# Rounding the attention-output tile's SBUF base down to a 512-byte offset, with the scratch-area bound adjusted

A Trainium2 kernel in raw Bass, reviewed for correctness before it was run.

## The reference

~~~python
import numpy as np
import jax
import jax.numpy as jnp
def _softmax(x, axis=-1):
    return jax.nn.softmax(x, axis=axis)
def _gelu(x):
    return jax.nn.gelu(x, approximate=True)
def _silu(x):
    return jax.nn.silu(x)
def _sigmoid(x):
    return jax.nn.sigmoid(x)
def _layernorm(x, axis=-1, eps=1e-05):
    m = jnp.mean(x, axis=axis, keepdims=True)
    v = jnp.var(x, axis=axis, keepdims=True)
    return (x - m) / jnp.sqrt(v + eps)
def _scatter_add(tgt, idx, src, axis=0):
    return tgt.at[idx].add(src)
def _segment_sum(src, seg, n):
    return jax.ops.segment_sum(src, seg, n)
kernel_name = 'mk_gps_d1_gnn_r16_cd2c35'
def setup_inputs(seed: int=0):
    np.random.seed(seed)
    _w = jnp.asarray
    def _rec_inputs():
        import jax
        import jax.numpy as jnp
        _gk = jax.random.key(seed)
        x = -0.0002117 + 1 * jax.random.normal(jax.random.fold_in(_gk, 1), (625, 1024), jnp.float32)
        src = jax.random.randint(jax.random.fold_in(_gk, 2), (20000,), 0, 625, jnp.int32)
        dst = jnp.minimum((625 * jax.random.uniform(jax.random.fold_in(_gk, 3), (20000,)) ** 2.0).astype(jnp.int32), 9999)
        _o = jnp.argsort(dst, stable=True)
        src = src[_o]
        dst = dst[_o]
        return (x, src, dst)
    x, src, dst = _rec_inputs()
    def _L0_gnn_setup():
        import jax, jax.numpy as jnp
        import numpy as np
        N_NODES = 25000
        N_EDGES = 25000
        D = 1024
        def _sage_layer(h, edge_src, edge_dst, deg_inv, W_self, W_neigh, b):
            msg = h[edge_src]
            agg = jax.ops.segment_sum(msg, edge_dst, num_segments=h.shape[0])
            mean = agg * deg_inv[:, None]
            return h @ W_self + mean @ W_neigh + b
        key = jax.random.key(seed)
        ks = jax.random.split(key, 8)
        s = 1.0 / np.sqrt(D)
        return {'x': jax.random.normal(ks[0], (N_NODES, D), dtype=jnp.float32), 'edge_src': jax.random.randint(ks[1], (N_EDGES,), 0, N_NODES, dtype=jnp.int32), 'edge_dst': jax.random.randint(ks[2], (N_EDGES,), 0, N_NODES, dtype=jnp.int32), 'W_self0': jax.random.normal(ks[3], (D, D), dtype=jnp.float32) * s, 'W_neigh0': jax.random.normal(ks[4], (D, D), dtype=jnp.float32) * s, 'b0': jnp.zeros((D,), dtype=jnp.float32), 'W_self1': jax.random.normal(ks[5], (D, D), dtype=jnp.float32) * s, 'W_neigh1': jax.random.normal(ks[6], (D, D), dtype=jnp.float32) * s, 'b1': jnp.zeros((D,), dtype=jnp.float32)}
    _L0_gnn_all = _L0_gnn_setup()
    _L0_gnn_in = {k: v for k, v in _L0_gnn_all.items() if k in ('W_self0', 'W_neigh0', 'b0', 'W_self1', 'W_neigh1', 'b1')}
    del _L0_gnn_all
    def _L0_mix_setup():
        import jax, jax.numpy as jnp
        import numpy as np
        B, T, DIM, H, DH = (4, 256, 1024, 16, 64)
        key = jax.random.key(seed)
        ks = jax.random.split(key, 6)
        s = lambda fan_in: 1.0 / np.sqrt(fan_in)
        x = jax.random.normal(ks[0], (B, T, DIM), dtype=jnp.float32)
        Wq = jax.random.uniform(ks[1], (DIM, H * DH), jnp.float32, -s(DIM), s(DIM))
        Wk = jax.random.uniform(ks[2], (DIM, H * DH), jnp.float32, -s(DIM), s(DIM))
        Wv = jax.random.uniform(ks[3], (DIM, H * DH), jnp.float32, -s(DIM), s(DIM))
        Wo = jax.random.uniform(ks[4], (H * DH, DIM), jnp.float32, -s(H * DH), s(H * DH))
        bo = jax.random.uniform(ks[5], (DIM,), jnp.float32, -s(H * DH), s(H * DH))
        return {'x': x, 'Wq': Wq, 'Wk': Wk, 'Wv': Wv, 'Wo': Wo, 'bo': bo}
    _L0_mix_all = _L0_mix_setup()
    _L0_mix_in = {k: v for k, v in _L0_mix_all.items() if k in ('Wq', 'Wk', 'Wv', 'Wo', 'bo')}
    del _L0_mix_all
    def _L0_ffn_setup():
        import jax, jax.numpy as jnp
        import numpy as np
        D = 1024
        F = 1024
        E = 8
        K = 2
        B, T = (2, 128)
        def _moe_forward(x, router_w, w1, w2, shared_gate_up, shared_down, shared_gate_w):
            b, t, d = x.shape
            xf = x.reshape(-1, d)
            n = xf.shape[0]
            logits = xf @ router_w
            probs = jax.nn.softmax(logits, axis=-1)
            topw, topi = jax.lax.top_k(probs, K)
            combine = jnp.zeros((n, E), dtype=probs.dtype).at[jnp.arange(n)[:, None], topi].add(topw)
            h = jax.nn.silu(jnp.einsum('nd,edf->nef', xf, w1))
            ye = jnp.einsum('nef,efd->ned', h, w2)
            routed = jnp.einsum('ne,ned->nd', combine, ye)
            gu = xf @ shared_gate_up
            gate, up = (gu[:, :F], gu[:, F:])
            shared = jax.nn.silu(gate) * up @ shared_down
            shared = jax.nn.sigmoid(xf @ shared_gate_w) * shared
            return (routed + shared).reshape(b, t, d)
        key = jax.random.key(seed)
        ks = jax.random.split(key, 7)
        std = 0.02
        x = jax.random.normal(ks[0], (B, T, D), dtype=jnp.float32)
        router_w = jax.random.normal(ks[1], (D, E), dtype=jnp.float32) * std
        w1 = jax.random.normal(ks[2], (E, D, F), dtype=jnp.float32) * std
        w2 = jax.random.normal(ks[3], (E, F, D), dtype=jnp.float32) * std
        shared_gate_up = jax.random.normal(ks[4], (D, 2 * F), dtype=jnp.float32) * std
        shared_down = jax.random.normal(ks[5], (F, D), dtype=jnp.float32) * std
        shared_gate_w = jax.random.normal(ks[6], (D, 1), dtype=jnp.float32) * std
        return {'x': x, 'router_w': router_w, 'w1': w1, 'w2': w2, 'shared_gate_up': shared_gate_up, 'shared_down': shared_down, 'shared_gate_w': shared_gate_w}
    _L0_ffn_all = _L0_ffn_setup()
    _L0_ffn_in = {k: v for k, v in _L0_ffn_all.items() if k in ('router_w', 'w1', 'w2', 'shared_gate_up', 'shared_down', 'shared_gate_w')}
    del _L0_ffn_all
    return {'x': x, 'src': src, 'dst': dst, 'L0_gnn_W_self0': _L0_gnn_in['W_self0'], 'L0_gnn_W_neigh0': _L0_gnn_in['W_neigh0'], 'L0_gnn_b0': _L0_gnn_in['b0'], 'L0_gnn_W_self1': _L0_gnn_in['W_self1'], 'L0_gnn_W_neigh1': _L0_gnn_in['W_neigh1'], 'L0_gnn_b1': _L0_gnn_in['b1'], 'L0_mix_Wq': _L0_mix_in['Wq'], 'L0_mix_Wk': _L0_mix_in['Wk'], 'L0_mix_Wv': _L0_mix_in['Wv'], 'L0_mix_Wo': _L0_mix_in['Wo'], 'L0_mix_bo': _L0_mix_in['bo'], 'L0_ffn_router_w': _L0_ffn_in['router_w'], 'L0_ffn_w1': _L0_ffn_in['w1'], 'L0_ffn_w2': _L0_ffn_in['w2'], 'L0_ffn_shared_gate_up': _L0_ffn_in['shared_gate_up'], 'L0_ffn_shared_down': _L0_ffn_in['shared_down'], 'L0_ffn_shared_gate_w': _L0_ffn_in['shared_gate_w']}
def reference(x, src, dst, L0_gnn_W_self0, L0_gnn_W_neigh0, L0_gnn_b0, L0_gnn_W_self1, L0_gnn_W_neigh1, L0_gnn_b1, L0_mix_Wq, L0_mix_Wk, L0_mix_Wv, L0_mix_Wo, L0_mix_bo, L0_ffn_router_w, L0_ffn_w1, L0_ffn_w2, L0_ffn_shared_gate_up, L0_ffn_shared_down, L0_ffn_shared_gate_w):
    import jax
    import jax.numpy as jnp
    def _L0_gnn_ref(x, edge_src, edge_dst, W_self0, W_neigh0, b0, W_self1, W_neigh1, b1):
        import jax, jax.numpy as jnp
        import numpy as np
        N_NODES = 25000
        N_EDGES = 25000
        D = 1024
        def _sage_layer(h, edge_src, edge_dst, deg_inv, W_self, W_neigh, b):
            msg = h[edge_src]
            agg = jax.ops.segment_sum(msg, edge_dst, num_segments=h.shape[0])
            mean = agg * deg_inv[:, None]
            return h @ W_self + mean @ W_neigh + b
        N = x.shape[0]
        deg = jax.ops.segment_sum(jnp.ones_like(edge_dst, dtype=x.dtype), edge_dst, num_segments=N)
        deg_inv = 1.0 / jnp.maximum(deg, 1.0)
        h = jax.nn.relu(_sage_layer(x, edge_src, edge_dst, deg_inv, W_self0, W_neigh0, b0))
        out = _sage_layer(h, edge_src, edge_dst, deg_inv, W_self1, W_neigh1, b1)
        return out
    def _L0_mix_ref(x, Wq, Wk, Wv, Wo, bo):
        import jax, jax.numpy as jnp
        import numpy as np
        B, T, DIM, H, DH = (4, 256, 1024, 16, 64)
        b, t, _ = x.shape
        to_heads = lambda y: y.reshape(b, t, H, DH).transpose(0, 2, 1, 3)
        q = to_heads(x @ Wq)
        k = to_heads(x @ Wk)
        v = to_heads(x @ Wv)
        q = jax.nn.softmax(q, axis=-1) * DH ** (-0.5)
        k = jax.nn.softmax(k, axis=-2)
        context = jnp.einsum('bhnd,bhne->bhde', k, v)
        attn = jnp.einsum('bhnd,bhde->bhne', q, context)
        attn = attn.transpose(0, 2, 1, 3).reshape(b, t, H * DH)
        return attn @ Wo + bo
    def _L0_ffn_ref(x, router_w, w1, w2, shared_gate_up, shared_down, shared_gate_w):
        import jax, jax.numpy as jnp
        import numpy as np
        D = 1024
        F = 1024
        E = 8
        K = 2
        B, T = (2, 128)
        def _moe_forward(x, router_w, w1, w2, shared_gate_up, shared_down, shared_gate_w):
            b, t, d = x.shape
            xf = x.reshape(-1, d)
            n = xf.shape[0]
            logits = xf @ router_w
            probs = jax.nn.softmax(logits, axis=-1)
            topw, topi = jax.lax.top_k(probs, K)
            combine = jnp.zeros((n, E), dtype=probs.dtype).at[jnp.arange(n)[:, None], topi].add(topw)
            h = jax.nn.silu(jnp.einsum('nd,edf->nef', xf, w1))
            ye = jnp.einsum('nef,efd->ned', h, w2)
            routed = jnp.einsum('ne,ned->nd', combine, ye)
            gu = xf @ shared_gate_up
            gate, up = (gu[:, :F], gu[:, F:])
            shared = jax.nn.silu(gate) * up @ shared_down
            shared = jax.nn.sigmoid(xf @ shared_gate_w) * shared
            return (routed + shared).reshape(b, t, d)
        return _moe_forward(x, router_w, w1, w2, shared_gate_up, shared_down, shared_gate_w)
    xn = _layernorm(x, axis=-1)
    x = x + _L0_gnn_ref(xn, src, dst, L0_gnn_W_self0, L0_gnn_W_neigh0, L0_gnn_b0, L0_gnn_W_self1, L0_gnn_W_neigh1, L0_gnn_b1) + _L0_mix_ref(xn[None], L0_mix_Wq, L0_mix_Wk, L0_mix_Wv, L0_mix_Wo, L0_mix_bo)[0]
    x = x + _L0_ffn_ref(_layernorm(x, axis=-1)[None], L0_ffn_router_w, L0_ffn_w1, L0_ffn_w2, L0_ffn_shared_gate_up, L0_ffn_shared_down, L0_ffn_shared_gate_w)[0]
    return x
_drawn_inputs = setup_inputs
def setup_inputs(seed=0):
    import zlib
    import numpy as np
    out = dict(_drawn_inputs(seed))
    spreads = {'L0_gnn_b0': (0.0, 0.1), 'L0_gnn_b1': (0.0, 0.1)}
    factors = {'L0_mix_Wq': 8.0,
     'L0_mix_Wk': 8.0,
     'L0_mix_Wv': 8.0,
     'L0_mix_Wo': 8.0,
     'L0_mix_bo': 3.876,
     'L0_ffn_shared_gate_w': 3.059}
    for name, (base, spread) in spreads.items():
        noise = np.random.default_rng([zlib.crc32(name.encode()), seed]).standard_normal(out[name].shape)
        drawn = base * np.exp(spread * noise) if base else spread * noise
        out[name] = jnp.asarray(drawn.astype(out[name].dtype))
    for name, factor in factors.items():
        out[name] = (out[name] * factor).astype(out[name].dtype)
    return out
~~~

## The kernel before

This version passed the check below.

Parts that the change does not touch are left out, as marked.

~~~python
import concourse.bass as bass
from concourse import mybir
from contextlib import ExitStack
def gps_layer(nc, x, src, dst, w_self0, w_neigh0, b0, w_self1, w_neigh1, b1,
              wq, wk, wv, wo, bo, router_w, w1, w2, gate_up, down, gate_w, out):
    f32, f32r, f16, b16 = mybir.dt.float32, mybir.dt.float32r, mybir.dt.float16, mybir.dt.bfloat16
    i32, u32 = mybir.dt.int32, mybir.dt.uint32
    ALU, ACT, AX = mybir.AluOpType, mybir.ActivationFunctionType, mybir.AxisListType
    N, D = x.shape
    E = src.shape[0]
    T = 128
    NT = -(-N // T)
    LAST = N - (NT - 1) * T
    EVEN = LAST // 16 * 16
    R = lambda i: T if i < NT - 1 else LAST
    KF = D // 128
    HW = D // 2
    HK = KF // 2
    TP, TQ = 628, 640
    TH = TP // 2
    LASTH = N - TH
    DH = 64
    HH = HW // DH
    X = router_w.shape[1]
    XP = X + 2
    B, BS = 224, 224
    BROWS = (128, B - 128)
    BC = len(BROWS)
    CAPS = (208, 208, 152, 152, 152, 128, 128)
    ORDER = (1, 7, 2, 6, 3, 4, 5)
    FIXED = len(ORDER)
    assert sorted(ORDER) == list(range(1, X)) and len(CAPS) == FIXED and max(CAPS) <= B
    CAP = [CAPS[r - 1] for r in ORDER]
    ROWS_OF = [(128, c - 128) if c > 128 else (c,) for c in CAP] + [BROWS]
    TILE_AT = [sum(len(rows) for rows in ROWS_OF[:q]) for q in range(FIXED + 1)]
    FIRST_ROW = [sum(CAP[:q]) for q in range(FIXED + 1)]
    STATIC = FIRST_ROW[FIXED]
    by_cap = sorted(CAPS)
    MAXB = 1 + max(m + (2 * N - sum(by_cap[:m - 1]) - m) // B for m in range(1, X + 1))
    SLOTS = STATIC + MAXB * B
    SLOTC = -(-SLOTS // 112)
    ZEROED = [(r, min(T, SLOTS - r)) for r in range(STATIC, SLOTS, T)]
    EVENC = E // 128
    NC = -(-E // 128)
    EDGES = E - EVENC * 128
    QUARTERS = 4
    TD = TP // QUARTERS
    BINS = QUARTERS * NT
    GE = 256
    PER = 2
    CG = GE // 128
    GC = PER * CG
    NP = -(-NC // 16) * 16
    NG = -(-((E + BINS * (GE - 1)) // GE) // PER) * PER
    CU = NG // PER
    LC = CU * GC
    PU = KF
    PC = -(-NC // PU)
    GBUF, IL = 3, 2
    GSH = 8
    CODE = 64
    EPS = 1e-5
    EXACT = 4096
    SPARE = E // (EXACT + 1)
    SEL0 = T - 32
    SELN = -(-(LAST + SPARE - SEL0) // 8) * 8
    RX = lambda i: T if i < NT - 1 else LAST + SPARE
    assert (NT - 1) * T + LAST == N and EDGES == 32 and TD * QUARTERS == TP and CODE + TD < 255 and GE == 1 << GSH and LC <= 256
    assert CG == IL and BINS == 20
    halves = lambda m: [m[:, h * HW:(h + 1) * HW].rearrange("(k p) n -> p k n", p=128) for h in range(2)]
    gate, up = gate_up[:, 0:D], gate_up[:, D:2 * D]
    V, K, Q, O = halves(wv), halves(wk), halves(wq), halves(wo)
    N0, S0, N1, S1 = halves(w_neigh0), halves(w_self0), halves(w_neigh1), halves(w_self1)
    G, U, Dn = halves(gate), halves(up), halves(down)
    STREAM = [V[0], V[1], K[0], K[1], Q[0], Q[1], O[0], O[1], N0[0], N0[1], S0[0], S0[1],
              N1[0], S1[0], N1[1], S1[1], G[0], U[0], G[1], U[1], Dn[0]]
    (J_V, J_K, J_Q, J_O, J_L0, J_L1, J_GU, J_D, J_X) = (0, 2, 4, 6, 8, 12, 16, 20, 21)
    w1v = w1.rearrange("e (k p) n -> p e k n", p=128)
    w2v = w2.rearrange("e (k p) n -> p e k n", p=128)
    RING = 4
    WARM = (11, 10)
    units = [("xt", 0)]
    for i in range(NT):
        units += [("v", 0, i)] + ([("xt", i + 1)] if i + 1 < NT else [])
    units += [("v", 1, 0), ("v", 1, 1), ("rank",)] + [("v", 1, i) for i in range(2, NT)]
    KLAG = QLAG = 2
    Q_SPLITS = {0: (5, 0), 1: (5, 1), NT + 1: (6, 0), NT + 2: (6, 1)}
    BEHIND_QT = {2 * NT - 2: [0], 2 * NT - 1: [1], 2 * NT: [2], 2 * NT + 1: [3, 4]}
    for m in range(KF + KLAG - 1):
        units += ([("k", m)] if m < KF else []) + ([("kt", m - KLAG)] if m >= KLAG else []) + ([("perm", m - 1)] if m else [])
    Q_COUNTS = {m: [m] for m in range(2 * NT - QLAG)}
    IN_Q = len(Q_COUNTS)
    BEHIND_Q = {0: [("kt", KF - 1), ("ctx", 0)], 1: [("ctx", 1)]}
    for m in range(2 * NT + QLAG):
        if m < 2 * NT:
            units += [("q", m)] + BEHIND_Q.get(m, [])
        if m >= QLAG:
            units += [("qt", m - QLAG)]
        units += [("cnt", u) for u in Q_COUNTS.get(m, [])]
        units += [("at", i) for i in BEHIND_QT.get(m, [])]
    mains = [(name, h, i) for name in ("o", "g0") for h in range(2) for i in range(NT)]
    SPLIT_AT = {1: 0, 2: 1}
    behind = {key: 2 for key in mains}
    behind[("o", 0, NT - 2)] += CU - IN_Q - 2 * len(mains)
    assert behind[("o", 0, NT - 2)] in (1, 2, 3)
    mixed, u = [], IN_Q
    for m, key in enumerate(mains):
        mixed.append(key)
        for _ in range(behind[key]):
            mixed.append(("cnt", u))
            u += 1
    assert u == CU
    units += mixed
    counts_behind = {key: [k[1] for k in mixed[n + 1:mixed.index(mains[m + 1]) if m + 1 < len(mains) else None]]
                     for m, key in enumerate(mains) for n in [mixed.index(key)]}
    chunks_of = lambda u: range(u * PC, min((u + 1) * PC, NC))
    next_job = lambda key: (J_O if key[0] == "o" else J_L0) + key[1] + 1
    units += [("hs", 0), ("hs", 1), ("deg",), ("hs", 2), ("over",), ("hs", 3), ("sel", 0), ("sel", 1), ("sel", 2)]
    units += [("h", n) for n in range(HK)]
    for n in range(HK, KF):
        units += [("hs", n), ("h", n)]
    for h in range(2):
        units += [("g1", h, i) for i in range(NT)]
        for i in range(NT):
            units += [("x1", h, i)] + ([("sel", 3 + h)] if i == 0 else []) + ([("x2t", i - 1)] if h and i else [])
    GEARLY = 2
    units += [("gt", 0), ("lg",), ("gt", 1), ("x2t", NT - 1), ("lt",)]
    for h in range(2):
        units += [("gt", h * HK + n) for n in range(HK) if h or n >= GEARLY] + ([("pos",)] if h == 0 else [])
        units += [("up", h * HK + n) for n in range(HK)]
    xe_units = lambda q: [("xe", q, s, f) for s in range(len(ROWS_OF[q])) for f in range(2)]
    y_units = lambda q: [("y", q, h, s) for h in range(2) for s in range(len(ROWS_OF[q]))]
    ONE = [len(rows) == 1 for rows in ROWS_OF]
    TURNED = [len(rows) == 2 and sum(rows) <= 160 for rows in ROWS_OF]
    assert not TURNED[FIXED]
    he_units = lambda q: [("hu", q, h) for h in range(2)] if ONE[q] else [("he", q, n) for n in range(KF // 2)]
    def between(q, following):
        if ONE[q]:
            return [("ht", q, 0)] + following[:2] + [("ht", q, 1)] + following[2:] + y_units(q)
        if TURNED[q]:
            yf, y = [("yf", q, n) for n in range(KF // 2)], y_units(q)
            return following[:2] + yf[:3] + y[:2] + yf[3:] + following[2:] + y[2:]
        return following[:2] + y_units(q)[:1] + following[2:] + y_units(q)[1:]
    units += [("sd", 0, 0)] + xe_units(0)
    units += [("sd", 0, i) for i in range(1, NT)]
    for q in range(FIXED):
        units += he_units(q) + between(q, xe_units(q + 1))
    U0 = len(units)
    place = {key: n for n, key in enumerate(units)}
    LOOP = FIXED
    AGAIN = FIXED + 1
    ROWS_OF.append(BROWS)
    block_units = he_units(LOOP) + between(LOOP, xe_units(AGAIN))
    BU = len(block_units) // RING
    assert BU * RING == len(block_units)
    place.update({key: U0 + n for n, key in enumerate(block_units)})
    place.update({("sd", 1, i): U0 + i for i in range(NT)})
    slot = lambda key: place[key] % RING
    use = lambda key: place[key] // RING
    last_unit = {J_V: ("v", 0, NT - 1), J_V + 1: ("v", 1, NT - 1), J_GU: ("gt", HK - 1), J_GU + 1: ("up", HK - 1),
                 J_GU + 2: ("gt", KF - 1), J_GU + 3: ("up", KF - 1), J_D: ("sd", 0, NT - 1)}
    for h in range(2):
        last_unit.update({J_K + h: ("k", (h + 1) * HK - 1), J_Q + h: ("q", (h + 1) * NT - 1), J_O + h: ("o", h, NT - 1),
                          J_L0 + h: ("g0", h, NT - 1), J_L0 + 2 + h: ("hs", (h + 1) * HK - 1),
                          J_L1 + 2 * h: ("g1", h, NT - 1), J_L1 + 2 * h + 1: ("x1", h, NT - 1)})
        last_unit.update({J_X + 4 * q + h: ("hu", q, h) if ONE[q] else ("he", q, (h + 1) * HK // 2 - 1) for q in range(LOOP + 1)})
        last_unit.update({J_X + 4 * q + 2 + h: ("yf", q, 2 * h + 1) if TURNED[q] and (q, h) != (LOOP - 1, 1) else ("y", q, h, len(ROWS_OF[q]) - 1)
                          for q in range(LOOP + 1)})
    J_LOOP = J_X + 4 * FIXED
    assert J_D == J_X - 1 and place[last_unit[J_LOOP - 1]] == U0 - 1
    PARTS = 4
    PK = KF // PARTS
    parts = lambda job: 2 if job < J_X else PARTS
    count_at = lambda job, s: 2 * job + s + 1 if job < J_X else 2 * J_X + PARTS * (job - J_X) + s + 1
    attn_d = nc.dram_tensor("attn_out", (N, D), f32, kind="Internal").ap()
    xn2_d = nc.dram_tensor("xn2_rows", (N, D), f32, kind="Internal").ap()
    slot_d = nc.dram_tensor("token_of_slot", (112 * SLOTC, 1), u32, kind="Internal").ap()
    y_d = nc.dram_tensor("expert_rows", (SLOTS, D), f32, kind="Internal").ap()
    y_b = y_d[STATIC:SLOTS, :].rearrange("(j r) f -> r j f", r=B)
    block_rows = lambda s: slice(s * 128, s * 128 + BROWS[s])
    y_block = lambda j, s, f0, f1: y_b[block_rows(s), bass.ds(j, 1), f0:f1].rearrange("p c f -> p (c f)")
    tile = lambda i: slice(i * T, i * T + R(i))
    FULL = (NT - 1) * T
    def in_pieces(t, a):
        return [(t[:, 0:NT - 1, :], a[0:FULL, :].rearrange("(i p) f -> p i f", p=T)),
                (t[0:EVEN, NT - 1, :], a[FULL:FULL + EVEN, :]),
                (t[EVEN:LAST, NT - 1, :], a[FULL + EVEN:N, :])]
    def row_pieces(i):
        return [(0, T)] if i < NT - 1 else [(0, EVEN), (EVEN, LAST)]
    PIECES = 3
    ctx = ExitStack()
    with ctx:
        sem = lambda name: ctx.enter_context(nc.semaphore(name))
        BASE = (nc.sbuf_base + 31) // 32 * 32
        def at(name, offset, shape, dt):
            return nc.alloc_sbuf_tensor_at(name, shape, dt, offset=BASE + offset)
        HALF = KF * HW * 4
        o_w = 0
        o_raw = o_w + 4 * HALF
        R1 = o_raw + HALF
        R1S = 2 * NT * D * 4
        R2 = R1 + R1S
        PAIR = 2 * KF * TQ * 4
        assert NT * 128 == TQ
        RC = R2 + PAIR
        CS = (NT * TP * 4 + 31) // 32 * 32
        RCS = 2 * CS
        RG = RC + RCS
        RGS = NT * D * 4
        o_misc = RG + RGS
        w_hi = [at(f"w_hi{b}", o_w + 2 * b * HALF, [128, KF, HW], f32r) for b in range(2)]
        w_lo = [at(f"w_lo{b}", o_w + (2 * b + 1) * HALF, [128, KF, HW], f32r) for b in range(2)]
        w_raw = [at(f"w_raw{b}", o_raw + b * HALF // 2, [128, HK, HW], f32) for b in range(2)]
        xt_hi = at("xt_hi", R1, [128, KF, TQ], f32r)
        xt_lo = at("xt_lo", R1 + PAIR // 2, [128, KF, TQ], f32r)
        x1 = at("x1", R1, [T, NT, D], f32)
        part = at("part", R1 + R1S // 2, [T, NT, D], f32)
        gate_s = at("gate_s", R1 + R1S // 2, [128, HK, TP], f32)
        PART = PK * HW * 4
        xg = at("xg", R1 + R1S // 2 + 3 * PART, [128, BC, D], f32)
        assert HK * TP * 4 <= 3 * PART and 3 * PART + BC * D * 4 <= R1S // 2
        TAIL = R2 + RGS
        k_tok = at("k_tok", R2, [T, NT, D], f32)
        at_lo = at("at_lo", R2, [128, KF, TQ], f32r)
        k_exp = at("k_exp", TAIL, [128, 2, TP], f32)
        q_s = at("q_s", TAIL, [T, 2, HW], f32)
        o_s = at("o_s", TAIL, [T, 2, HW], f32)
        ctx_s = at("ctx_s", TAIL + 2 * TP * 4, [128, KF, 128], f32)
        q_t = [at("q_first", RG, [128, HK, TQ], f32),
               at("q_second", TAIL + 2 * TP * 4 + KF * 512, [128, HK, TP], f32)]
        bias_o = at("bias_o", TAIL + 2 * TP * 4 + KF * 512, [T, 2, D], f32)
        t2_hi = at("t2_hi", R2, [128, KF, TQ], f32r)
        t2_lo = at("t2_lo", R2 + PAIR // 2, [128, KF, TQ], f32r)
        n_hi = at("n_hi", R2 + HK * TQ * 4, [T, HK, NT, 128], f32r)
        n_lo = at("n_lo", R2 + PAIR // 2 + HK * TQ * 4, [T, HK, NT, 128], f32r)
        XE = KF * BS * 4
        xe = at("xe", R2, [128, 2, KF, BS], f32r)
        xe_hi, xe_lo = xe[:, 0, :, :], xe[:, 1, :, :]
        he = at("he", R2 + 2 * XE, [128, 2, KF, BS], f32r)
        he_hi, he_lo = he[:, 0, :, :], he[:, 1, :, :]
        y_s = at("y_s", R2 + 4 * XE, [128, 2, HW], f32)
        he_s = at("he_s", R2 + 4 * XE + 2 * HW * 4, [128, 2, 2, B], f32)
        he_t = at("he_t", R2 + 4 * XE + 2 * HW * 4, [128, 2, HW], f32)
        R2_PART = 4 * XE + 4 * HW * 4
        assert 4 * B * 4 <= 2 * HW * 4 and R2_PART + PART <= PAIR
        c_f = at("c_f", RC, [T, NT, TP], f32)
        c_lo = at("c_lo", RC, [T, NT, TP], f32r)
        c_hi = at("c_hi", RC + CS, [T, NT, TP], f32r)
        v_tok = at("v_tok", RG, [T, NT, D], f32)
        at_hi = at("at_hi", RG, [128, KF, TQ], f32r)
        g_hi = at("g_hi", RG, [T, NT, HW], f32r)
        g_lo = at("g_lo", RG + RGS // 2, [T, NT, HW], f32r)
        y_g = [at("y_first", R1 + R1S // 2, [T, NT, D], f32), at("y_second", R2, [T, NT, D], f32)]
        assert R1S // 2 <= 4 * XE
        s_hi = at("s_hi", RC, [128, KF, TQ], f32r)
        s_lo = at("s_lo", RC + PAIR // 2, [128, KF, TQ], f32r)
        o_route = RC + PAIR
        x_s = at("x_s", RC, [T, NT, D], f32)
        off = [R2]
        def following(name, shape, dt, size):
            t = at(name, off[0], shape, dt)
            off[0] += (shape[1] * (shape[2] if len(shape) > 2 else 1) * size + 31) // 32 * 32
            return t
        src_i = following("src_i", [128, NP], i32, 4)
        dst_i = following("dst_i", [128, NP], i32, 4)
        bin_i = following("bin_i", [128, NP], i32, 4)
        src_l = following("src_l", [128, NP], i32, 4)
        dst_h = following("dst_h", [128, NP], f32, 4)
        bin_f = following("bin_f", [128, NP], f16, 2)
        iota_b = following("iota_b", [128, BINS, IL], f16, 2)
        bin_oh = following("bin_oh", [128, BINS, NP], f16, 2)
        rank = following("rank", [128, BINS, NP], f16, 2)
        rows16 = following("rows16", [128, BINS], f16, 2)
        row_n = following("row_n", [128, BINS], f32, 4)
        pre = following("pre", [T, 2, BINS + 1], f32, 4)
        dif = following("dif", [T, 2, BINS], f32, 4)
        grp_i = following("grp_i", [T, BINS], i32, 4)
        grp = following("grp", [T, BINS], f32, 4)
        grp_end = following("grp_end", [T, BINS], f32, 4)
        ones_b = following("ones_b", [T, BINS], f32, 4)
        first = following("first", [T, BINS], f32, 4)
        grp_past = following("grp_past", [T, BINS, IL], f16, 2)
        iota_g = following("iota_g", [T, NG], f16, 2)
        pos_i = following("pos_i", [128, NP], i32, 4)
        pos_p = following("pos_p", [128, NP], i32, 4)
        dst_l = following("dst_l", [128, NP], i32, 4)
        dst_exp = following("dst_exp", [128, NP], i32, 4)
        src_high = following("src_high", [128, NP], i32, 4)
        edge_f = following("edge_f", [128, NP], f32, 4)
        assert off[0] <= TAIL + 2 * TP * 4
        place_f = at("place_f", RC, [128, BINS, NP], f32)
        past = at("past", RC + BINS * NP * 4, [T, BINS, NG], f16)
        assert BINS * (NP * 4 + NG * 2) <= RGS
        off = [RC + RGS]
        slot_p = following("slot_p", [128, NP], b16, 2)
        slot_c = following("slot_c", [128, NP], b16, 2)
        edge_v = following("edge_v", [128, NP], b16, 2)
        iota_n = following("iota_n", [128, TD, IL], f16, 2)
        iota_c = following("iota_c", [128, LC, IL], b16, 2)
        src_f = following("src_f", [128, LC], f32, 4)
        dst16 = following("dst16", [128, LC], f16, 2)
        assert off[0] <= RC + RCS
        list_s = at("list_s", RC + RGS, [128, LC], i32)
        assert LC * 4 <= 3 * NP * 2
        off = [RC + CS]
        dst_oh = [following(f"dst_oh{b}", [128, PER * TD, IL], f16, 2) for b in range(GBUF)]
        src_oh = [following(f"src_oh{b}", [128, GC, 128], f16, 2) for b in range(GBUF)]
        bin_at = at("bin_at", RC + RGS - NG * 4 // 32 * 32 - 32, [1, NG], i32)
        assert off[0] <= RC + RGS - NG * 4 // 32 * 32 - 32
        LIST = RC - (LC * 4 + 31) // 32 * 32
        list_f = at("list_f", LIST, [128, LC], f32)
        assert LIST >= TAIL + 2 * TP * 4 + KF * 512 + HK * TP * 4
        PA, PB_ = PC * 128 * 2, PC * LC * 2
        by_place = [at(f"by_place{b}", RC + b * (PA + PB_), [128, PC // IL * 128, IL], b16) for b in range(2)]
        by_column = [at("by_column0", RC + PA, [128, PC // IL * LC, IL], b16),
                     at("by_column1", TAIL + 2 * TP * 4 + KF * 512, [128, PC // IL * LC, IL], b16)]
        assert PC % IL == 0 and PU * PC == NP and PB_ % 32 == 0
        assert 2 * PA + PB_ <= RGS - NG * 4 - 32 and PB_ <= HK * TP * 4
        z_first = at("z_first", R2, [128, HK, TQ], f32)
        z_s = at("z_s", RC, [128, 2, TP], f32)
        z_own = at("z_own", RC + 2 * TP * 4, [128, 2, TP], f32)
        deg_r = at("deg_r", RC + 4 * TP * 4, [T, TP], f32)
        assert 5 * TP * 4 <= CS
        deg_s = at("deg_s", TAIL + 2 * HW * 4, [T, TP], f32)
        off = [TAIL + 2 * HW * 4 + (TP * 4 + 31) // 32 * 32]
        iota_s = following("iota_s", [T, SELN], f32, 4)
        c_max = following("c_max", [T, NT], f32, 4)
        over = following("over", [T, NT], f16, 2)
        over_sum = following("over_sum", [T, NT], f32, 4)
        over_row = following("over_row", [T, 1], f32, 4)
        spare = following("spare", [T, NT], f32, 4)
        assert off[0] <= TAIL + 2 * TP * 4 + KF * 512
        col_sum = at("col_sum", TAIL + 2 * HW * 4, [T, TP], f32)
        off = [o_misc]
        ident = following("ident", [128, 128], f32, 4)
        b0_s = following("b0_s", [128, KF], f32, 4)
        st = following("st", [T, 2, 6], f32, 4)
        mv = following("mv", [T, 2], f32, 4)
        col = following("col", [T, 8], f32, 4)
        ve = col[:, 0:1]
        sq = col[:, 1:2]
        rs = col[:, 2:3]
        rt = col[:, 3:4]
        nm = col[:, 4:5]
        o_sel = off[0]
        k_m2 = following("k_m2", [128, 2, 2], f32, 4)
        k_nm = following("k_nm", [128, 2], f32, 4)
        k_sum = following("k_sum", [128, KF, 2], f32, 4)
        k_rs = following("k_rs", [128, KF], f32, 4)
        q_m = following("q_m", [T, HH], f32, 4)
        q_sum = following("q_sum", [T, HH], f32, 4)
        ones = following("ones", [128, 128], f32, 4)
        sel_oh = at("sel_oh", o_sel, [T, NT, SELN], f32r)
        deg_p = at("deg_p", o_sel + (NT + 1) * SELN * 4, [T, NT], f32)
        ident_r = at("ident_r", o_sel + NT * SELN * 4, [T, SELN], f32r)
        assert o_sel + (NT + 1) * SELN * 4 + 32 <= off[0] and SELN % 8 == 0
        rw_raw = following("rw_raw", [128, KF, XP], f32, 4)
        rw = following("rw", [128, KF, 2 * XP], f32r, 4)
        rw_hi, rw_lo = rw[:, :, 0:XP], rw[:, :, XP:2 * XP]
        tri = following("tri", [T, 128], f16, 2)
        ones16 = following("ones16", [T, T], f16, 2)
        tok_id = following("tok_id", [T, NT], u32, 4)
        slots = following("slots", [T, 2, NT], u32, 4)
        wts = following("wts", [T, 3, NT], f32, 4)
        cols = following("cols", [128, BC, MAXB], u32, 4)
        cols_f = following("cols_f", [128, TILE_AT[FIXED]], u32, 4)
        idx2 = following("idx2", [128, BC], u32, 4)
        table = following("table", [1, 2, FIXED + MAXB], i32, 4)
        assert BASE + off[0] <= nc.sbuf_usable_end, (BASE + off[0], nc.sbuf_usable_end)
        late_raw = [at(f"w_late{s}", R2 + R2_PART if s == 3 else R1 + R1S // 2 + s * PART, [128, PK, HW], f32) for s in range(PARTS)]
        raw_part = lambda job, s: (late_raw[s][:, :, :] if (job - J_X) % 2 else w_raw[s // 2][:, s % 2 * PK:(s % 2 + 1) * PK, :])
        off = [o_route]
        lgT = following("lgT", [2 * XP, TP], f32, 4)
        lg = following("lg", [T, NT, XP], f32, 4)
        pr = following("pr", [T, NT, X], f32, 4)
        eq = following("eq", [T, NT, X], f32, 4)
        m1 = following("m1", [T, NT, X], f32, 4)
        m2 = following("m2", [T, NT, X], f32, 4)
        mm = following("mm", [T, NT, X], f16, 2)
        r1 = following("r1", [T, NT], f32, 4)
        iota_m8 = following("iota_m8", [T, X], f32, 4)
        start = following("start", [T, X], f32, 4)
        iota_j = following("iota_j", [T, MAXB], f32, 4)
        nb = following("nb", [T, X], f32, 4)
        cum = following("cum", [T, 2, X], f32, 4)
        zslot = following("zslot", [112, SLOTC], u32, 4)
        iota_q = following("iota_q", [T, X], f32, 4)
        cap_q = following("cap_q", [T, X], f32, 4)
        base_q = following("base_q", [T, X], f32, 4)
        assert off[0] <= RG + RGS, (off[0], RG + RGS)
        off = [o_route]
        ind = following("ind", [T, MAXB, X], f32, 4)
        je = following("je", [T, MAXB], f32, 4)
        size_key = following("size_key", [T, X], f32, 4)
        larger = following("larger", [T, X, X], f32, 4)
        size_rank = following("size_rank", [T, X], f32, 4)
        at_q = following("at_q", [T, X, X], f32, 4)
        of_q = following("of_q", [T, 3 * X, X], f32, 4)
        cap = following("cap", [T, X], f32, 4)
        base_e = following("base_e", [T, X], f32, 4)
        expert_q = following("expert_q", [T, X], f32, 4)
        left = following("left", [T, X], f32, 4)
        inside = following("inside", [T, NT, X], f32, 4)
        assert off[0] <= o_route + 2 * TP * 2
        YW = max([sum(rows) for rows, turned in zip(ROWS_OF, TURNED) if turned])
        y_f = at("y_f", o_route, [128, 3, 2, YW], f32)
        y_f3 = at("y_f3", R2 + 4 * XE + 2 * HW * 4, [128, 2, YW], f32)
        assert 6 * YW * 4 <= RG + RGS - o_route and 2 * YW * 4 <= 2 * HW * 4
        y_feat = lambda q, n: (y_f[:, n, :, :] if n < 3 else y_f3[:, :, :])[:, :, 0:sum(ROWS_OF[q])]
        ps = [ctx.enter_context(nc.psum_tensor(f"ps{n}", [128, 2, 512], f32)) for n in range(RING)]
        PS = lambda key: ps[slot(key)]
        PB = lambda key: ps[slot(key)][:, 0, :]
        as32 = lambda ap: ap.bitcast(f32)
        as_i = lambda t: t[:, :].bitcast(i32)
        moving = lambda key: PS(key)[:, :, 0:TH]
        own = lambda n: z_first[:, n, 0:TP] if n < HK else z_own[:, n % 2, :]
        by_half = lambda ap: ap.rearrange("p (c n) -> p c n", c=2)
        def halved(t, k, p=128):
            return t[0:p, k, 0:TP].rearrange("p (c n) -> p c n", c=2)
        ready = [sem(f"psum_ready{n}") for n in range(RING)]
        free = [sem(f"psum_free{n}") for n in range(RING)]
        w_loaded = [sem(f"w_loaded{n}") for n in range(2)]
        part_loaded = [[sem(f"part_loaded{n}_{s}") for s in range(PARTS)] for n in range(2)]
        hi_done = sem("hi_done")
        lo_done = sem("lo_done")
        first_hi_done, first_lo_done, half_normal = sem("first_hi_done"), sem("first_lo_done"), sem("half_normal")
        x_loaded = [sem(f"x_loaded{i}") for i in range(NT)]
        idx_loaded, b0_loaded = sem("idx_loaded"), sem("b0_loaded")
        iota_n_set, rows_ready, bin_at_ready = sem("iota_n_set"), sem("rows_ready"), sem("bin_at_ready")
        perm_oh_ready = sem("perm_oh_ready")
        consts_set, c_cleared = sem("consts_set"), sem("c_cleared")
        oh_ready = sem("oh_ready")
        col_summed = sem("col_summed")
        src_abs, src_ready, list_ready = sem("src_abs"), sem("src_ready"), sem("list_ready")
        ln_var, ln_sqrt, ln_scale, ln_done = sem("ln_var"), sem("ln_sqrt"), sem("ln_scale"), sem("ln_done")
        c_ready = sem("c_ready")
        ch_done = sem("ch_done")
        cl_done = sem("cl_done")
        hi_out = sem("hi_out")
        lo_out = sem("lo_out")
        pads_set = sem("pads_set")
        v_done = sem("v_done")
        k_max, k_expd, kt_done, ctx_done = sem("k_max"), sem("k_expd"), sem("kt_done"), sem("ctx_done")
        q_sub, q_expd, q_done, qt_done = sem("q_sub"), sem("q_expd"), sem("q_done"), sem("qt_done")
        bias_loaded = sem("bias_loaded")
        o_copied = sem("o_copied")
        o_stored = [sem(f"o_stored{n}") for n in range(2)]
        h_relu = sem("h_relu")
        own_out = sem("own_out")
        over_ready, sel_ready, rows_moved = sem("over_ready"), sem("sel_ready"), sem("rows_moved")
        x1_loaded = sem("x1_loaded")
        rw_loaded, rwh_done, rwl_done = sem("rw_loaded"), sem("rwh_done"), sem("rwl_done")
        lgT_done, lg_sub, lg_expd, m_ready = sem("lgT_done"), sem("lg_sub"), sem("lg_expd"), sem("m_ready")
        t2_padded, route_set, slots_ready, table_ready = sem("t2_padded"), sem("route_set"), sem("slots_ready"), sem("table_ready")
        zero_stored, ids_stored, cols_loaded, xn2_stored = sem("zero_stored"), sem("ids_stored"), sem("cols_loaded"), sem("xn2_stored")
        idx_ready, xg_loaded = sem("idx_ready"), sem("xg_loaded")
        gate_done, prod_done = sem("gate_done"), sem("prod_done")
        he_copied, he_added, silu_done = sem("he_copied"), sem("he_added"), sem("silu_done")
        yf_copied, yf_added = sem("yf_copied"), sem("yf_added")
        y_copied = sem("y_copied")
        y_stored = [sem(f"y_stored{n}") for n in range(2)]
        gather_clear, y_zeroed = sem("gather_clear"), sem("y_zeroed")
        yg_loaded = [[sem(f"yg_loaded{i}_{c}") for c in range(2)] for i in range(NT)]
        out_ready, out_stored = sem("out_ready"), sem("out_stored")
        results = ([("xt", i, f) for i in range(NT) for f in range(2)] + [("at", i, f) for i in range(NT) for f in range(2)])
        results += [("g0", h, i) for h in range(2) for i in range(NT)] + [("h", n) for n in range(KF)]
        for h in range(2):
            results += [("g1", h, i) for i in range(NT)]
        results += [("x2t", i, f) for i in range(NT) for f in range(2)]
        results += [("up", n) for n in range(KF)] + xe_units(0)
        for q in range(FIXED):
            if ONE[q]:
                results += [("ht", q, 0)] + xe_units(q + 1)[:2] + [("ht", q, 1)] + xe_units(q + 1)[2:]
            else:
                results += he_units(q) + xe_units(q + 1)
        nth = {key: n + 1 for n, key in enumerate(results)}
        R0 = len(results)
        block_results = he_units(LOOP) + xe_units(AGAIN)
        nth.update({key: R0 + n + 1 for n, key in enumerate(block_results)})
        BR = len(block_results)
        rows_in = [max([nth[xe_units(q)[-1]]] + ([nth[("ht", q - 1, 1)]] if q and ONE[q - 1] else [])) for q in range(LOOP + 1)]
        sums = [sum(0 if one else KF // 2 for one in ONE[:q]) for q in range(LOOP + 1)]
        turns = [sum(KF // 2 if turned else 0 for turned in TURNED[:q]) for q in range(LOOP + 1)]
        silus = [sum(2 if one else KF // 2 for one in ONE[:q]) for q in range(LOOP + 1)]
        gathered = [16 * sum(len(rows) for rows in ROWS_OF[:q + 1]) for q in range(AGAIN + 1)]
        stores = [[32 * sum(len(rows) > s for rows in ROWS_OF[:q]) for s in range(BC)] for q in range(LOOP + 1)]
        copies = [sum(2 * len(rows) for rows in ROWS_OF[:q]) for q in range(LOOP + 1)]
        by = lambda count, j, per: count if j is None else j * per + count
        HQ = HW // 2
        OUT_PARTS = [(0, 0, D), (1, 0, D), (NT - 1, 0, HW), (2, 0, D), (3, 0, HW), (3, HW, D),
                     (NT - 1, HW, HW + HQ), (NT - 1, HW + HQ, D)]
        LAST_PARTS = [(n, part) for n, part in enumerate(OUT_PARTS) if part[0] == NT - 1]
        GATHERS = (0, 1, NT - 1, 2, 3)
        half_ready = sem("half_ready")
        block = ctx.enter_context(nc.Block())
        @block.sync
        def _(sp):
            def load_x(i):
                for p0, p1 in row_pieces(i):
                    sp.dma_start(x_s[p0:p1, i, :], x[i * T + p0:i * T + p1, :]).then_inc(x_loaded[i], 16)
            def load_first(s):
                sp.dma_start(w_raw[s][:, :, :], STREAM[0][:, s * HK:(s + 1) * HK, :]).then_inc(w_loaded[s], 16)
# ... lines 503 to 666 left out
        def _(act):
# ... lines 668 to 761 left out
            def attention_hi(i):
                wait_unit(("at", i))
                for f in range(2):
                    copy(at_hi[:, f * HK:(f + 1) * HK, tile(i)],
                         PS(("at", i))[:, f, 0:HK * R(i)].rearrange("p (k t) -> p k t", t=R(i))).then_inc(hi_out, 1)
            def source_one_hots(g):
# ... lines 768 to 995 left out
        def _(dve):
            V_ = nc.vector
# ... lines 998 to 1080 left out
            def firsts():
                dve.wait_ge(consts_set, 1)
                wait_unit(("rank",))
                NB = BINS
# ... lines 1085 to 1273 left out
            def attention_lo(i):
                for f in range(2):
                    at_ = (slice(None), slice(f * HK, (f + 1) * HK), tile(i))
                    dve.wait_ge(hi_out, nth[("at", i, f)])
                    V_.tensor_tensor(at_lo[at_], PS(("at", i))[:, f, 0:HK * R(i)].rearrange("p (k t) -> p k t", t=R(i)),
                                     as32(at_hi[at_]), ALU.subtract).then_inc(lo_out, 1)
                V_.drain().then_inc(free[slot(("at", i))], 1)
            heads = lambda ap: ap.rearrange("p (h d) -> p h d", d=DH)
# ... lines 1282 to 1670 left out
        def _(pe):
# ... lines 1672 to 1698 left out
            def by_features(key, n, operand, job, stop=True, banks=(0, 1)):
# ... lines 1700 to 1705 left out
                return last
            XT, T2, AT, SH, HE = (xt_hi, xt_lo), (t2_hi, t2_lo), (at_hi, at_lo), (s_hi, s_lo), (he_hi, he_lo)
            def transposes(key, source, count, width, ins, base=None):
                claim(key, base)
# ... lines 1710 to 1937 left out
            for h in range(2):
# ... lines 1939 to 1946 left out
                for i in range(NT):
# ... lines 1948 to 1960 left out
                    if h and i:
                        normal_across(i - 1)
            assert TH <= (NT - 2) * T
            weights(J_GU)
            def gates(n, c):
# ... lines 1966 to 2138 left out
_INS = ['x', 'src', 'dst', 'L0_gnn_W_self0', 'L0_gnn_W_neigh0', 'L0_gnn_b0', 'L0_gnn_W_self1', 'L0_gnn_W_neigh1',
        'L0_gnn_b1', 'L0_mix_Wq', 'L0_mix_Wk', 'L0_mix_Wv', 'L0_mix_Wo', 'L0_mix_bo', 'L0_ffn_router_w', 'L0_ffn_w1',
        'L0_ffn_w2', 'L0_ffn_shared_gate_up', 'L0_ffn_shared_down', 'L0_ffn_shared_gate_w']
def kernel(**inputs):
# ... lines 2143 to 2148 left out
    for name in _INS:
        a = _np.ascontiguousarray(inputs[name])
        arrays[f"in_{name}"] = a
        args.append(nc.dram_tensor(f"in_{name}", a.shape, _mybir.dt.from_np(a.dtype), kind="ExternalInput").ap())
    shape = arrays["in_x"].shape
    args.append(nc.dram_tensor("out_0", shape, _mybir.dt.float32, kind="ExternalOutput").ap())
# ... lines 2155 to 2158 left out
~~~

## The change

The high half of the transposed attention output, `at_hi`, is placed at `RG - RG % 512`, so that it starts on a 512-byte multiple within the kernel's SBUF area. It borrows the few bytes below `RG` that the edge-count scratch leaves unused at that time. The scratch bound becomes `off[0] <= RG - RG % 512`, so the build shows that the sorting and counting lists stay below the new base.

~~~diff
--- before.py
+++ after.py
@@ -246,9 +246,9 @@
         c_f = at("c_f", RC, [T, NT, TP], f32)
         c_lo = at("c_lo", RC, [T, NT, TP], f32r)
         c_hi = at("c_hi", RC + CS, [T, NT, TP], f32r)
         v_tok = at("v_tok", RG, [T, NT, D], f32)
-        at_hi = at("at_hi", RG, [128, KF, TQ], f32r)
+        at_hi = at("at_hi", RG - RG % 512, [128, KF, TQ], f32r)
         g_hi = at("g_hi", RG, [T, NT, HW], f32r)
         g_lo = at("g_lo", RG + RGS // 2, [T, NT, HW], f32r)
         y_g = [at("y_first", R1 + R1S // 2, [T, NT, D], f32), at("y_second", R2, [T, NT, D], f32)]
         assert R1S // 2 <= 4 * XE
@@ -298,9 +298,9 @@
         iota_n = following("iota_n", [128, TD, IL], f16, 2)
         iota_c = following("iota_c", [128, LC, IL], b16, 2)
         src_f = following("src_f", [128, LC], f32, 4)
         dst16 = following("dst16", [128, LC], f16, 2)
-        assert off[0] <= RC + RCS
+        assert off[0] <= RG - RG % 512
         list_s = at("list_s", RC + RGS, [128, LC], i32)
         assert LC * 4 <= 3 * NP * 2
         off = [RC + CS]
         dst_oh = [following(f"dst_oh{b}", [128, PER * TD, IL], f16, 2) for b in range(GBUF)]
~~~

## The check

The check is the build for the chip, then a run in the instruction-level simulator with its race detector on. The run must end, and the outputs must be finite and agree with the reference within bounds. The ways it can end:

A. it passes
B. a data race: two accesses to the same memory (SBUF, PSUM or DRAM) that nothing orders, a PSUM bank conflict among them
C. a semaphore race: a wait that different increments can meet, or an increment or clear that is not ordered with a wait and can change what the wait sees
D. deadlock or hang: instructions wait on each other for ever, whether the build finds the cycle, the simulator stops, or the run times out
E. NaN or inf turns up in an output or on the way
F. wrong values: finite, but they differ from the reference by more than the check allows
G. a read of memory that was never written or still holds another tile's data, or an access out of bounds
H. the build refuses the kernel: no space, an operand or instruction that the hardware rules do not allow, or a check of the builder such as low-precision accumulation
I. the chip stops the program with an error

## The review, before the run

**Layout in numbers.** With N=625 and D=1024, NT=5, LAST=113, TP=628, TQ=640 and HALF=16384.
- R1=81920, R2=122880 and RC=163840.
- CS=12576 and RCS=25152, so RG=188992 and `o_misc`=209472.
- `RG % 512` is 64, so `at_hi` moves down 16 fp32 columns, to 188928..209408.

**Build.** The lists that start at `RC + RGS` (184320) end after `dst16` at 187936. The new assert holds, and the address stays 32-byte aligned. No space or alignment refusal is visible.

**Counting scratch.** `dst_oh` and `src_oh` run from 176416 to 183328, and `bin_at` ends below 184320. None of them reaches 188928.

**`c_hi`.** It spans 176416..188976, so its last 48 bytes now lie under `at_hi[:, 0, 0:12]`, which the new assert does not cover. `c_hi` also lies over the counting buffers, so it can only be filled after the last `cnt` unit. That unit comes behind every `o` unit on PE. PE matmuls complete in program order (Trainium skill, TensorE page), so the `o` reads of `at_hi` are finished by then. The existing reuse by `g_hi` rests on the same order. Safe.

**`v_tok`.** Its last readers are the `ctx` units, which precede all `qt` and `at` units. Safe.

**`q_t[0]`, the doubtful place.** `q_first` sits at `RG` with shape `[128, HK, TQ]`. Before the change, `at_hi[:, k, t]` for k<4 occupied exactly the bytes of `q_first[:, k, t]`. Unit `("at", i)` could then write its result over the query columns of the same token tile, which its own matmul had just consumed. The TQ pitch of `q_first`, against TP for `q_second`, serves this overlay.

After the change, `at_hi[:, k, t]` lies on flat column `k*640 + t - 16` of `q_first`.
- For tiles 1 to 4 the shifted write reaches only the previous tile's last 16 tokens and its own, which have been read.
- For tile 0 and k=1..4, columns t=0..15 land on `q_first[:, k-1, 624:640]`.
- Column 624 is a real token. `tile(4)` is 512:625, so `("at", 4)` reads it.
- So `at_hi[:, k, 0]` replaces the query of token 624 in all four chunks of the first half. Chunks 0..2 go in the `f=0` copy and chunk 3 in the `f=1` copy.

**Is that a race?** `qt` 4 fills token 624 of the first half before `at` 0, which already needs `qt` 5. From `BEHIND_QT` the units after `at` 0 are q9, qt7, at1, qt8, at2, qt9, at3, at4, with no `cnt` between them because `Q_COUNTS` stops at m=7.
- With RING=4, qt8 takes the slot of `at` 0 and must wait for its `free`.
- DVE gives that `free` in `attention_lo`, after `dve.wait_ge(hi_out, nth[("at", i, f)])`, so the ACT copy has finished.
- `at` 4 follows qt8 on PE. The overwrite is ordered before the read, so the damage is deterministic and the race detector has nothing to report.

**Semaphores.** No count or wait changes, so there is no new deadlock or semaphore race.

**Size of the error.** A head's true query is a softmax over 64 features times 1/8, summing to 0.125. The replacement is attention output of token 0, signed and roughly 0.2 per element. It multiplies context entries of order 2, so eight heads of token 624 come out several times too large. `Wo` (scaled by 8) spreads this over all 1024 features of row 624, with an error of order 10 against outputs of a few units. The layer norm, the routing and the output of that row then also differ. All values stay finite, and other tokens keep their values. A wrong row of that size exceeds any sensible bound.

**Uninitialised reads.** The clobbered bytes were written, by `at_hi` data. The kernel aliases raw tensors throughout, so an ownership refusal is unlikely.

**Least trust:** `at_hi` against `q_first`, column 624.

Chances: A 4%, B 5%, C 1%, D 1%, E 1%, F 84%, G 3%, H 1%, I 0%.

Forecast: F

## The result

The version read memory that it had not written, or went out of bounds.

~~~text
RuntimeError: Attempt to read data for sbuf tensor q_first_67 (id: 24) accessed memory that's potentially conflicting with
  - at_hi_83 (line 196, 
~~~

## The repair

A later version passed the same check. Against the failing version:

~~~diff
--- before.py
+++ after.py
@@ -220,19 +220,19 @@
         xg = at("xg", R1 + R1S // 2 + 3 * PART, [128, BC, D], f32)
         assert HK * TP * 4 <= 3 * PART and 3 * PART + BC * D * 4 <= R1S // 2
         TAIL = R2 + RGS
         k_tok = at("k_tok", R2, [T, NT, D], f32)
         at_lo = at("at_lo", R2, [128, KF, TQ], f32r)
         k_exp = at("k_exp", TAIL, [128, 2, TP], f32)
         q_s = at("q_s", TAIL, [T, 2, HW], f32)
         o_s = at("o_s", TAIL, [T, 2, HW], f32)
         ctx_s = at("ctx_s", TAIL + 2 * TP * 4, [128, KF, 128], f32)
-        q_t = [at("q_first", RG, [128, HK, TQ], f32),
+        q_t = [at("q_first", RG - RG % 512, [128, HK, TQ], f32),
                at("q_second", TAIL + 2 * TP * 4 + KF * 512, [128, HK, TP], f32)]
         bias_o = at("bias_o", TAIL + 2 * TP * 4 + KF * 512, [T, 2, D], f32)
         t2_hi = at("t2_hi", R2, [128, KF, TQ], f32r)
         t2_lo = at("t2_lo", R2 + PAIR // 2, [128, KF, TQ], f32r)
         n_hi = at("n_hi", R2 + HK * TQ * 4, [T, HK, NT, 128], f32r)
         n_lo = at("n_lo", R2 + PAIR // 2 + HK * TQ * 4, [T, HK, NT, 128], f32r)
         XE = KF * BS * 4
         xe = at("xe", R2, [128, 2, KF, BS], f32r)
         xe_hi, xe_lo = xe[:, 0, :, :], xe[:, 1, :, :]
~~~

## Why

**The fault.** The change moves one of two tensors that share bytes on purpose. `at_hi` goes to `RG - RG % 512`, while `q_t[0]` stays at `at("q_first", RG, [128, HK, TQ], f32)`. The later half of the diff, the tightened assert, only concerns the counting scratch below.

Before the change both started at `RG` with the same row pitch, `TQ` = 640. For k < 4, `at_hi[:, k, t]` was then byte for byte `q_first[:, k, t]`. Unit `("at", i)` could write its result over the query columns of token tile i, which its own matmuls had already consumed.

**The arithmetic.** `RG` is 188992 and `RG % 512` is 64, so `at_hi` starts 64 bytes, or 16 fp32 columns, lower. `at_hi[:, k, t]` now lies on flat column `k*640 + t - 16` of `q_first`.
- For tiles 1 to 4 the shifted write reaches the last 16 columns of the previous tile and the tile's own columns, all of which have been read.
- For tile 0 with k = 1..4, columns t = 0..15 land on `q_first[:, k-1, 624:640]`.
- `tile(4)` is 512:625, so column 624 is a real token, still to be read in all four chunks.

**The order.** From the unit list, `("qt", 4)` comes before `("at", 0)`, and after it come q9, qt7, at1, qt8, at2, qt9, at3, at4. The query of token 624 is therefore in place, then `attention_hi(0)` overwrites it through `copy(at_hi[...])`. Unit `("at", 4)` then reads `q_first`. The bytes it asks for were last written under the name `at_hi`.

That is what the message says: a read for `q_first_67` touches memory "potentially conflicting with" `at_hi_83`. The run stops there, before any output is compared.

**The repair.** Its only line puts `q_first` at `RG - RG % 512` as well. Both tensors again share base and pitch, so within `q_first` each `at` write falls only on query columns of its own tile. This cures the shift between the two; it does not merely quiet the checker, because the query of token 624 is no longer overwritten before its use. The new low 64 bytes of `q_first` are clear of the sorting and counting lists by the same assert, `off[0] <= RG - RG % 512`.

`at_hi` keeps its moved base in the repaired version. Its new 48-byte overlap with the end of `c_hi` is therefore not what failed. Restoring `at_hi` to `RG` instead should also remove the fault.

**Not settled.** The message is cut off and does not name the reading instruction, the columns or the trip. The bodies of the `qt` and `at` matmuls are among the lines left out. That the refused read is the one in `("at", 4)` at column 624 follows from the layout and the unit order, not from the message.

## On a chip

By the code, it would do harm: `("at", 0)` replaces the first-half query values of token 624, and `("at", 4)` then multiplies with those replaced values, so row 624 of the attention output comes out wrong but finite. This rests on the printed layout and unit order; nothing was run on a chip.

## The review in hindsight

The review named the pair in the message, `at_hi` against `q_first`, and the column that the layout gives, 624, but chose F with 84% and gave G only 3%.

The step that went wrong is "The kernel aliases raw tensors throughout, so an ownership refusal is unlikely." It took the aliasing throughout the kernel as a sign that the simulator tolerates reading one tensor's bytes under another's name. The earlier version was no such evidence for this pair. With equal bases and pitches, a tile's `q_first` columns were read before its `at_hi` columns were written, so no read of `q_first` met `at_hi` data.

The review's own line, "The clobbered bytes were written, by `at_hi` data", describes the very read the simulator refuses. Such a refusal comes while the kernel runs, ahead of any comparison with the reference, so it had to rank before wrong values.

The ordering argument agrees with the result: the message shown reports no race, though the run stopped there. The estimate of the numerical error was never tested, since the run stopped first.

## What to carry to other kernels

When one of two tensors that overlay each other in place is moved, move its partner too and check the partner's new bytes against its other neighbours, or recompute for every index which partner element each write now covers, whether that element has been read, and what orders that read before the write. An assert on the neighbouring scratch says nothing about the intended overlay. When a tensor's live SBUF bytes are overwritten under another name and then read under the first by a plain matmul, as `q_first` is here, expect the simulator to refuse the read before any wrong value reaches the output check. Overlapping allocations that passed before do not show that such a read is allowed.
